# A change to a kernel

A Trainium2 kernel in raw Bass. Each change is traced through the code before it is run; then its result is given, and at the end why.

## The inputs

From the reference program:

~~~python
kernel_name = 'mk_seq_preln_d4_jaxref_r8_9c3d10'
~~~

The reference program's inputs, by name, type and shape:

~~~text
L0_attn_x: float32 [8, 256, 256]
L0_attn_wq: float32 [256, 256]
L0_attn_wk: float32 [256, 256]
L0_attn_wv: float32 [256, 256]
L0_attn_wo: float32 [256, 256]
L0_attn_bo: float32 [256]
L0_ffn_w_gate: float32 [256, 64]
L0_ffn_w_shared_up: float32 [256, 128]
L0_ffn_w_shared_down: float32 [64, 256]
L0_ffn_w_up: float32 [64, 256, 64]
L0_ffn_w_down: float32 [64, 32, 256]
L1_attn_wq: float32 [256, 256]
L1_attn_wk: float32 [256, 256]
L1_attn_wv: float32 [256, 256]
L1_attn_wo: float32 [256, 256]
L1_attn_rel_pos: float32 [127, 8]
L1_ffn_in_gamma: float32 [256]
L1_ffn_in_beta: float32 [256]
L1_ffn_agg_w: float32 [256, 256]
L1_ffn_agg_b: float32 [256]
L1_ffn_pn_gamma: float32 [256]
L1_ffn_pn_beta: float32 [256]
L1_ffn_d1_w: float32 [256, 1024]
L1_ffn_d1_b: float32 [1024]
L1_ffn_d2_w: float32 [1024, 256]
L1_ffn_d2_b: float32 [256]
L1_ffn_bc_w: float32 [256, 256]
L1_ffn_bc_b: float32 [256]
L1_ffn_gate_w: float32 [256, 256]
L1_ffn_gate_b: float32 [256]
L1_ffn_out_gamma: float32 [256]
L1_ffn_out_beta: float32 [256]
L2_attn_wq: float32 [256, 2048]
L2_attn_bq: float32 [2048]
L2_attn_wkv: float32 [256, 1024]
L2_attn_bkv: float32 [1024]
L2_attn_wo: float32 [2048, 256]
L2_ffn_Wsh_up: float32 [2, 256, 128]
L2_ffn_Wsh_down: float32 [2, 128, 256]
L2_ffn_Wrt_up: float32 [16, 256, 128]
L2_ffn_Wrt_down: float32 [16, 128, 256]
L2_ffn_W_router: float32 [256, 16]
L3_attn_Wq: float32 [3072, 256]
L3_attn_Wk: float32 [3072, 256]
L3_attn_Wv: float32 [2048, 256]
L3_attn_Wo: float32 [256, 2048]
L3_ffn_gate_w: float32 [256, 32]
L3_ffn_w_gate: float32 [32, 256, 176]
L3_ffn_w_up: float32 [32, 256, 176]
L3_ffn_w_down: float32 [32, 176, 256]
L3_ffn_sw_gate: float32 [256, 352]
L3_ffn_sw_up: float32 [256, 352]
L3_ffn_sw_down: float32 [352, 256]
~~~

## The kernel

This version passes the check below. Parts that the changes do not touch are left out, as marked.

~~~python
import math
from contextlib import ExitStack
import numpy as np
import concourse.bass as bass
from concourse import mybir
F32 = mybir.dt.float32
F32R = mybir.dt.float32r
BF16 = mybir.dt.bfloat16
I32 = mybir.dt.int32
ALU = mybir.AluOpType
ACT = mybir.ActivationFunctionType
AX = mybir.AxisListType
P = 128
B, S, C = 8, 256, 256
TILES = B * S // P
KT = C // P
QT = S // P
# ... lines 18 to 23 stand in the diff
        return
    eng.wait_ge(sem, value)
class Stage:
    def __init__(self, core):
        self.nc, self.core, self.stack, self.sems = core.nc, core, ExitStack(), []
# ... lines 29 to 36 left out
    def sb(self, name, shape, dtype=F32):
        return self.stack.enter_context(self.nc.sbuf_tensor(self.core.unique(name), shape, dtype))
    def sem(self, name):
        s = self.nc.alloc_semaphore(self.core.unique(name))
        self.sems.append(s)
        return s
class Core:
    def __init__(self, nc, stack):
        self.nc, self.count = nc, 0
        def sb(name, shape, dtype=F32):
            return stack.enter_context(nc.sbuf_tensor(name, shape, dtype))
        self.x = sb("x_sb", [P, TILES, C])
        self.rstd = sb("rstd", [P, TILES])
# ... lines 50 to 55 stand in the diff
                                             for name in ("norm_t_high", "norm_t_low"))
        self.bank = [stack.enter_context(nc.psum_tensor(f"bank{i}", [P, 512], F32)) for i in range(8)]
# ... lines 58 to 60 left out
def load_stage(core, x_in, ident_in):
    nc = core.nc
    with Stage(core) as st:
        loaded, zeroed = st.sem("loaded"), st.sem("zeroed")
        with nc.Block() as block:
            @block.gpsimd
# ... lines 67 to 73 stand in the diff
                sp.dma_start(core.ident[:], ident_in).then_inc(loaded, 16)
# ... lines 75 to 88 left out
def norm_stage(core, early_loads=(), depth=4, eps=1e-5, whole=None, normed=None):
    nc, x = core.nc, core.x
    DEPTH, PART, BY_DVE = depth, 2 * QT, B // 2
    with Stage(core) as st:
# ... lines 93 to 101 left out
        bank = core.bank
        def columns(t, b):
            return t[:, :, b * S:(b + 1) * S]
        with nc.Block() as block:
# ... lines 106 to 110 left out
            def _(pool):
                nc.gpsimd.memset(minus_half[:], -0.5).then_inc(pool_step, 1)
                for n in range(TILES // PART):
                    part = slice(n * PART, (n + 1) * PART)
                    pool.wait_ge(meanvar_ready, (n + 1) * PART)
# ... lines 116 to 203 left out
        self.HG, self.G, self.rope, self.causal, self.scale = heads, groups, rope, causal, scale
# ... lines 205 to 208 left out
        at, self.segment, self.parts = 0, {}, []
        for name, width, s in zip(names, widths, scales):
# ... lines 211 to 213 left out
        self.wo_at, self.width = at, at + heads * C
# ... lines 215 to 224 left out
        self.sums = [i for i, p in enumerate(self.pieces) if p[1]]
def wide_attention_stage(core, cfg, w_in, consts_in):
    nc, x, bank = core.nc, core.x, core.bank
# ... lines 228 to 231 left out
    p_bank, s_bank, t_bank, o_bank, y_bank = bank[0:2], bank[2:4], bank[4], bank[5], bank[6:8]
# ... lines 233 to 247 left out
            zeroed = st.sem("zeroed")
# ... lines 249 to 253 left out
            bias = st.sb("bias", [P, G, HG + 1])
# ... lines 255 to 265 left out
        sums = [st.sb("sums", [P, QT]) for _ in range(2)]
        inv = [st.sb("inv", [P, QT]) for _ in range(2)]
# ... lines 268 to 698 left out
        self.scale = -1 / math.sqrt(self.D)
# ... lines 700 to 708 left out
def narrow_attention_stage(core, cfg, w_in, wo_in, rows_in, table_in, bias_in=None, blanks=None):
    nc, x, bank = core.nc, core.x, core.bank
# ... lines 711 to 713 left out
    W = KT * C
# ... lines 715 to 728 left out
        sums = [st.sb("sums", [P, QT, H]) for _ in range(2)]
        probs = [[st.sb("probs", [P, QT, S]) for _ in range(4)] for _ in range(2)]
        probs_t = [[st.sb("probs_t", [P, NB]) for _ in range(4)] for _ in range(2)]
        inv = st.sb("inv", [P, QT, H])
# ... lines 733 to 741 left out
        zeroed, bias_added = st.sem("zeroed"), st.sem("bias_added")
# ... lines 743 to 1033 left out
    def __init__(self, experts, top, groups, gated, act, router, capacity=None):
        self.E, self.top, self.NG, self.gated, self.act = experts, top, groups, gated, act
        self.router, self.capacity = router, capacity
        self.up = (2 if gated else 1) * KT * P
# ... lines 1038 to 1040 left out
        self.width = self.pick_at + P
def route_stage(core, cfg, w_in, gates_t, consts_in, early_loads):
    nc, bank, E = core.nc, core.bank, cfg.E
    FILL = 8 - cfg.top
    CHUNK = 512
# ... lines 1046 to 1051 left out
        logits_t = [st.sb("logits_t", [E, CHUNK]) for _ in range(2)]
        logits = st.sb("logits", [P, TILES, E])
        scored = st.sb("scored", [P, TILES, E])
# ... lines 1055 to 1058 left out
        total, inv, tile_max = (st.sb(n, [P, TILES]) for n in ("total", "inv", "tile_max"))
        gates = st.sb("gates", [P, TILES, P])
        w_loaded, w_high, w_low = st.sem("w_loaded"), st.sem("w_high"), st.sem("w_low")
        t_done, t_copied = st.sem("t_done"), st.sem("t_copied")
        logits_done, logits_ready = st.sem("logits_done"), st.sem("logits_ready")
        scored_ready, chain, gates_ready = st.sem("scored_ready"), st.sem("chain"), st.sem("gates_ready")
        g_done, g_high, g_low = st.sem("g_done"), st.sem("g_high"), st.sem("g_low")
        shifted_ready = st.sem("shifted_ready")
        if cfg.capacity:
            before = st.sb("before", [P, P])
# ... lines 1069 to 1137 left out
                def after(ins):
                    steps[0] += 1
                    ins.then_inc(chain, 1)
                    dve.wait_ge(chain, steps[0])
                def spread(t, n):
                    return t.rearrange("p (t a) -> p t a", a=1).to_broadcast([P, TILES, n])
# ... lines 1144 to 1219 left out
def experts_stage(core, cfg, w_in, gates_t, staged, w_loaded):
    nc, x, bank, NG = core.nc, core.x, core.bank, cfg.NG
    HALF, STEP = TILES * P // 2, 512
    a_bank, up_bank, pick_bank, y_bank = bank[0:2], bank[2], bank[3], bank[4:8]
    with Stage(core) as st:
# ... lines 1225 to 1260 left out
        with nc.Block() as block:
# ... lines 1262 to 1325 left out
            def _(act):
# ... lines 1327 to 1331 left out
                def work(g):
                    for s in range(2):
# ... lines 1334 to 1339 left out
                        nc.scalar.activation(hidden_parts[s][0][:], hidden[s][:], ACT.Copy).then_inc(hidden_high, 1)
# ... lines 1341 to 1344 left out
            def _(dve):
# ... lines 1346 to 1352 left out
                def add_to_x(c):
                    dve.wait_ge(y_done, c + 1)
                    for i, y in enumerate(y_bank):
                        tile = c * TILES // 2 + 2 * i
                        tiles = x[:, tile:tile + 2, :]
                        ins = nc.vector.tensor_tensor(tiles, y[:].rearrange("p (t c) -> p t c", t=2), tiles, ALU.add)
                    ins.then_inc(y_read, 1)
                def work(g):
                    for s in range(2):
# ... lines 1362 to 1366 left out
                        if cfg.gated:
                            dve.wait_ge(up_done, r + 1)
                            nc.vector.tensor_tensor(hidden[s][:], acted[s][:], up_bank[:], ALU.mult).then_inc(gated_ready, 1)
# ... lines 1370 to 1372 left out
                        nc.vector.tensor_tensor(hidden[s][:], source[:], pick_bank[:], ALU.mult).then_inc(hidden_ready, 1)
# ... lines 1374 to 1383 left out
class SparseExperts:
    def __init__(self, experts, top, hidden, gated, act, router, tiles, shared, sums, crowded):
# ... lines 1386 to 1410 stand in the diff
    def take(self, rows, shape, dtype=F32):
        n = math.prod(shape)
        floats = n if dtype != BF16 else -(-n // 2)
        part = self.tensor[0:rows, self.at:self.at + floats]
        self.at += floats
        if dtype != F32:
            part = part.bitcast(dtype)[:, 0:n]
# ... lines 1418 to 1438 stand in the diff
            self.tile = self.e >= 0
# ... lines 1440 to 1447 left out
    def steps_of(enter, up, turn, leave):
        for first, end in ((0, SHARED), (SHARED, N)):
            for n in range(first, end + 3):
# ... lines 1451 to 1458 stand in the diff
        weights = st.sb("weights", [P, E * W])
        shared = st.sb("shared", [P, max(shared_width, OUT_RING * C)])
        tile_rows = [norm_t[:, i * ROW:(i + 1) * ROW] for i in range(RING)]
        product = [shared[:, i * C:(i + 1) * C] for i in range(OUT_RING)]
        if cfg.crowded:
            rows_at = E * W - TILES * ROW
# ... lines 1465 to 1477 stand in the diff
        chosen = early.take(P, [TILES, E])
        best, slot_best = early.take(P, [TILES, 8]), early.take(P, [TILES, 8])
        total, inv, tile_max = (early.take(P, [TILES]) for _ in range(3))
        earlier = early.take(P, [P])
        earlier_bf, ones_bf = early.take(P, [P], BF16), early.take(P, [P], BF16)
# ... lines 1483 to 1501 stand in the diff
        gate = st.sb("gate", [P, RING])
        x_t = [st.sb("x_t", [P, KT, P]) for _ in range(2)]
        acted = [st.sb("acted", [P, LH]) for _ in range(2)]
# ... lines 1505 to 1511 stand in the diff
        row_normed, rows_ready = st.sem("row_normed"), st.sem("rows_ready")
        dispatched = [st.sem("dispatched") for _ in range(PORTIONS)]
        row_loaded = [st.sem("row_loaded") for _ in range(RING)]
        x_t_done, x_t_copied, gate_ready = st.sem("x_t_done"), st.sem("x_t_copied"), st.sem("gate_ready")
# ... lines 1516 to 1524 stand in the diff
        first_weights = (weights[:, 0:early_weights], weights_in[:, 0:early_weights]) if cfg.crowded else (weights[:], weights_in)
        norm_stage(core, [(router_w[:], router_in, router_loaded)] + [(t[:], source, tables_loaded) for t, source in zip(tables, tables_in)]
                   + [(shared[:, 0:shared_width], shared_in, shared_loaded), (*first_weights, weights_loaded)], whole=norm_kt, normed=normed)
        with nc.Block() as block:
            @block.sync
            def _(sp):
                if cfg.crowded:
                    sp.wait_ge(rows_ready, 1)
# ... lines 1533 to 1562 stand in the diff
                nc.tensor.matmul(count_bank[0:E, 0:P], before_bf[1][:, TILES, :], ones_bf, start=True, stop=True).then_inc(counts_done, 1)
                pe.wait_ge(tiles_ready, 1)
# ... lines 1565 to 1577 stand in the diff
                    for kt in range(KT):
                        ins = nc.tensor.transpose(x_bank[i.e % 2][:, kt * P:(kt + 1) * P], tile_rows[i.e % RING][:, kt * P:(kt + 1) * P],
# ... lines 1580 to 1613 left out
                pe.wait_ge(zeroed, 1)
# ... lines 1615 to 1625 stand in the diff
                    nc.scalar.activation(acted[i.n % 2][:, 0:i.hidden], up_bank[i.n % 2][:, 0:i.hidden], cfg.act)\
                        .then_inc(acted_ready if cfg.gated else hidden_ready, 1)
                def scaled(i):
# ... lines 1629 to 1639 stand in the diff
            def _(dve):
                count = [0]
                def after(ins):
                    count[0] += 1
                    ins.then_inc(chain, 1)
                    dve.wait_ge(chain, count[0])
                def spread(t, n):
                    return t.rearrange("p (t a) -> p t a", a=1).to_broadcast([P, TILES, n])
# ... lines 1648 to 1659 left out
                ins.then_inc(zeroed, 1)
                nc.vector.memset(ones_bf, 1.0)
# ... lines 1662 to 1668 stand in the diff
                    after(nc.vector.memset(group_values[:, :, GROUPS_OF:8], -BIG))
                dve.wait_ge(tables_loaded, 16 * len(tables))
# ... lines 1671 to 1682 stand in the diff
                    choose(group_values, group_replaced, group_chosen, GROUPS_OF, 2)
                    after(nc.vector.tensor_scalar(group_chosen, group_chosen, -MASKED, MASKED, ALU.mult, ALU.add))
# ... lines 1685 to 1702 left out
                dve.wait_ge(scored_ready, 1)
# ... lines 1704 to 1706 left out
                else:
                    after(nc.vector.tensor_tensor(scored, chosen, scored, ALU.mult))
# ... lines 1709 to 1737 stand in the diff
                    nc.vector.scalar_tensor_tensor(picked[:], row[:, SLOTS_AT:SLOTS_AT + E], own_slot[:, i.e:i.e + 1],
                                                   row[:, GATES_AT:GATES_AT + E], ALU.is_equal, ALU.mult,
                                                   accum_out=gate[:, i.e % RING:i.e % RING + 1]).then_inc(gate_ready, 1)
                def gated(i):
                    dve.wait_ge(acted_ready, i.n + 1)
                    need(dve, h_done, i.n - 1)
                    nc.vector.tensor_tensor(hidden[i.n % 2][:, 0:i.hidden], acted[i.n % 2][:, 0:i.hidden],
                                            up_bank[i.n % 2][:, i.hidden:2 * i.hidden], ALU.mult).then_inc(hidden_ready, 1)
# ... lines 1746 to 1750 left out
                def add_shared(i):
# ... lines 1752 to 1781 stand in the diff
    AGG, BC, D1, D2 = 0, KT * C, 2 * KT * C, 2 * KT * C + KT * hidden
    with Stage(core) as st:
# ... lines 1784 to 1786 left out
        rows = st.sb("rows", [B, 6, C])
        columns = st.sb("columns", [P, HB + 2 * KT])
        wide_rows = st.sb("wide_rows", [P, 2, C])
        gate = st.sb("gate", [P, KT, TILES * P])
        last, current, thought, thought_bias = (st.sb(n, [B, C]) for n in ("last", "current", "thought", "thought_bias"))
# ... lines 1792 to 1800 left out
        var_eps, rstd, shift = (st.sb(n, [P, TILES]) for n in ("var_eps", "rstd", "shift"))
        loaded, last_loaded = st.sem("loaded"), st.sem("last_loaded")
        gate_high, gate_low, gate_done, gate_ready = st.sem("gate_high"), st.sem("gate_low"), st.sem("gate_done"), st.sem("gate_ready")
# ... lines 1804 to 1816 left out
        with nc.Block() as block:
# ... lines 1818 to 1940 left out
            def _(dve):
                count = [0]
                def after(ins):
                    count[0] += 1
                    ins.then_inc(chain, 1)
                    dve.wait_ge(chain, count[0])
# ... lines 1947 to 1970 left out
                for n in range(steps):
# ... lines 1972 to 1975 left out
                    nc.vector.tensor_tensor(act_in[:], wide_bank[:, 0:HB * B].rearrange("p (h b) -> p h b", h=HB),
                                            columns[:, 0:HB].rearrange("p (h a) -> p h a", a=1).to_broadcast([P, HB, B]),
                                            ALU.add).then_inc(act_in_ready, 1)
# ... lines 1979 to 1982 left out
                dve.wait_ge(product_done, 2 + 2 * steps)
                nc.vector.tensor_tensor(message_t[:], wide_bank[:, 0:KT * B].rearrange("p (k b) -> p k b", k=KT),
                                        columns[:, HB + KT:HB + 2 * KT].rearrange("p (k a) -> p k a", a=1).to_broadcast([P, KT, B]),
                                        ALU.add).then_inc(message_ready, 1)
# ... lines 1987 to 1999 left out
                def make_shift(b):
                    dve.wait_ge(rstd_ready, b + 1)
                    nc.vector.scalar_tensor_tensor(tiles(shift, b), tiles(meanvar, b)[:, :, 0], -1.0, tiles(rstd, b),
                                                   ALU.mult, ALU.mult).then_inc(shift_ready, 1)
                def finish(b):
# ... lines 2005 to 2009 left out
                    nc.vector.tensor_tensor(tiles(x, b), tiles(x, b), tiles(z, b), ALU.add).then_inc(x_written, 1)
# ... lines 2011 to 2017 left out
def four_layers_kernel(nc, d, out):
    narrow = (NarrowAttention(16, causal=True), NarrowAttention(32, causal=False))
# ... lines 2020 to 2034 stand in the diff
            with Stage(core) as held:
# ... lines 2036 to 2061 left out
    later = np.where(n[None] > n[:, None], np.float32(-MASKED), np.float32(0))
    return np.concatenate([np.zeros((P, P), np.float32), later, np.zeros((P, P), np.float32)], axis=1)
# ... lines 2064 to 2072 left out
    inv = 1.0 / np.float32(10000.0) ** (np.arange(0, 64, 2, dtype=np.float32) / np.float32(64))
# ... lines 2074 to 2076 left out
    scale = np.float32(1 / 8)
# ... lines 2078 to 2095 left out
        blocks.append(np.concatenate(parts, axis=1))
    return np.stack(blocks)
def hidden_groups(ups, down, owner):
    rows = down.shape[0]
    whole = -(-rows // P) * P
# ... lines 2101 to 2104 left out
    for at in range(0, whole, P):
# ... lines 2106 to 2115 left out
    up, down, shared_up, shared_down = get(0, "w_up", "w_down", "w_shared_up", "w_shared_down")
# ... lines 2117 to 2119 left out
def expert_columns(ups, down):
    rows = down.shape[0]
    down = np.concatenate([down, np.zeros((-rows % P, C), down.dtype)])
    return np.concatenate([by_contraction(np.concatenate(ups, axis=1)), by_contraction(down)], axis=1)
def sparse_weights(i):
    up, down, shared_up, shared_down = (i[f"L2_ffn_{n}"] for n in ("Wrt_up", "Wrt_down", "Wsh_up", "Wsh_down"))
    gate_3, up_3, down_3 = (i[f"L3_ffn_{n}"] for n in ("w_gate", "w_up", "w_down"))
    shared_gate_3, shared_up_3, shared_down_3 = (i[f"L3_ffn_{n}"] for n in ("sw_gate", "sw_up", "sw_down"))
    parts = [slice(at, at + 176) for at in (0, 176)]
    return {"experts_2": np.concatenate([expert_columns([up[e]], down[e]) for e in range(16)], axis=1),
# ... lines 2130 to 2142 stand in the diff
    def by_tile(w):
        return w.reshape(KT, P, -1).transpose(1, 0, 2)
    n = np.arange(P)
    bias_2, value_bias_2 = wide_biases_2(i)
    return {
# ... lines 2148 to 2154 left out
        "place_1": head_rows(32)[0], "spread_1": head_rows(32)[1],
# ... lines 2156 to 2164 stand in the diff
        "thought_columns": np.concatenate([thought(w).reshape(-1, P) for w in ("d1_b", "gate_b", "bc_b")]).T,
# ... lines 2166 to 2177 left out
~~~

## The check

Each version is built for the chip and then run in the instruction-level simulator with its race detector on. The run must end, and the outputs must be finite and agree with the reference within bounds. A version can fail by a data race, a semaphore race, a deadlock, NaN or inf, wrong values, a read of memory that it has not written, or a refusal by the build. The simulator fills memory that was never written with NaN and refuses most reads of bytes that still belong to an earlier tile. The race detector takes semaphore waits and drains, with what follows from them, as order. Queue order serves between TensorE's matmuls and transposes, except in the row-tile case below; on another engine it does not order a compute instruction's write after an earlier compute instruction's read, whatever the distance. It also counts as data races, when nothing orders them, two engines on one PSUM bank and 32-partition quadrant, reads included; two matmuls from different row tiles of one tiling mode into one bank and quadrant; and two Pool instructions in which different Q7 cores both read or both write the same 16 partitions, the cores being counted from each operand's start partition. A wait on an engine's compute instruction covers its earlier compute instructions. Most reads of SBUF or PSUM bytes last written under another tensor's name are refused, padding included.

## Change 1, to the kernel above

~~~diff
--- before.py
+++ after.py
@@ -18,6 +18,7 @@
 BIG = 3.0e38
 MASKED = -1.0e30
 BLANK = 336
+BLANK_TILES = 47
 PAIRS = B // 2
 def need(eng, sem, value):
     if isinstance(value, int) and value <= 0:
@@ -50,6 +51,7 @@
         self.shift = sb("shift", [P, TILES])
         self.ident = sb("ident_sb", [P, P])
         self.blank = sb("blank", [P, BLANK])
+        self.blank_ids = sb("blank_ids", [P, BLANK_TILES], I32)
         self.ident_bf = sb("ident_bf", [P, P], BF16)
         self.split = ExitStack()
         self.norm_t_high, self.norm_t_low = (self.split.enter_context(nc.sbuf_tensor(name, [P, KT, TILES * P], F32R))
@@ -67,7 +69,8 @@
             def _(pool):
                 nc.gpsimd.memset(core.blank[:], 0.0).then_inc(zeroed, 1)
                 pool.wait_ge(zeroed, 1)
-                nc.gpsimd.iota(core.blank[:, C:C + 1].bitcast(I32), [[0, 1]], base=TILES * P, channel_multiplier=1)
+                nc.gpsimd.iota(core.blank[:, BLANK - 1:BLANK].bitcast(I32), [[0, 1]], base=TILES * P, channel_multiplier=1)
+                nc.gpsimd.iota(core.blank_ids[:], [[P, BLANK_TILES]], base=2 * TILES * P, channel_multiplier=1)
             @block.sync
             def _(sp):
                 sp.dma_start(core.x[:], x_in).then_inc(loaded, 16)
@@ -1386,25 +1389,38 @@
         self.E, self.top, self.H, self.gated, self.act = experts, top, hidden, gated, act
         self.router, self.tiles, self.shared, self.sums, self.crowded = router, tiles, shared, sums, crowded
         self.width = self.part_width(hidden)
-        self.row = -(-(C + 1 + 2 * experts) // 16) * 16
+        self.copies = 1 if sums else top
+        self.used = C + 1 + 2 * experts if sums else C + 2
+        self.row = -(-(self.used + (1 if sums else 0)) // 16) * 16
+        self.id_at = self.row - 1 if sums else C
+        assert not sums or self.row == BLANK
     def part_width(self, hidden):
         return KT * hidden * (2 if self.gated else 1) + -(-hidden // P) * C
-SUM_ROWS = TILES * P + P
 class Scratch:
     def __init__(self, core, name, cfg):
         self.cfg = cfg
         self.rows = core.nc.dram_tensor(f"rows_{name}", (cfg.tiles * P, cfg.row), F32).ap()
-        self.sums = [core.nc.dram_tensor(f"sums_{name}_{r}", (SUM_ROWS, C), F32).ap() for r in range(cfg.sums)]
+        if cfg.sums:
+            self.results = [core.nc.dram_tensor(f"sums_{name}_{r}", (TILES * P + P, C), F32).ap() for r in range(cfg.sums)]
+        else:
+            self.results = [core.nc.dram_tensor(f"products_{name}", ((cfg.top * TILES + cfg.tiles) * P, C), F32).ap()]
+            assert cfg.top == 2 and cfg.tiles == BLANK_TILES
         self.blank = core.nc.alloc_semaphore(f"blank_{name}")
-        self.WRITES = 1 + cfg.sums
+        self.blank_rows = core.nc.alloc_semaphore(f"blank_rows_{name}")
+        self.WRITES = cfg.sums or 1
 def write_blanks(core, sp, scratch):
     cfg = scratch.cfg
     sp.dma_start(scratch.rows.rearrange("(i p) r -> p i r", p=P),
                  core.blank[:, 0:cfg.row].rearrange("p (a r) -> p a r", a=1).to_broadcast([P, cfg.tiles, cfg.row]))\
-        .then_inc(scratch.blank, 16)
-    for s in scratch.sums:
-        sp.dma_start(s.rearrange("(i p) c -> p i c", p=P),
-                     core.blank[:, 0:C].rearrange("p (a c) -> p a c", a=1).to_broadcast([P, SUM_ROWS // P, C])).then_inc(scratch.blank, 16)
+        .then_inc(scratch.blank_rows, 16)
+    if cfg.sums:
+        for s in scratch.results:
+            sp.dma_start(s.rearrange("(i p) c -> p i c", p=P),
+                         core.blank[:, 0:C].rearrange("p (a c) -> p a c", a=1).to_broadcast([P, TILES + 1, C])).then_inc(scratch.blank, 16)
+    else:
+        sp.wait_ge(scratch.blank_rows, 16)
+        sp.dma_start(scratch.rows[:, cfg.id_at].rearrange("(i p) -> p i", p=P).bitcast(I32), core.blank_ids[:],
+                     allow_slow_non_contiguous=True).then_inc(scratch.blank, 16)
 class Arena:
     def __init__(self, tensor, at):
         self.tensor, self.at = tensor, at
@@ -1418,21 +1434,26 @@
         if len(shape) == 2:
             part = part.rearrange("p (a b) -> p a b", a=shape[0])
         return part
+QUARTERS = 4
+QUARTER = P // QUARTERS
 def sparse_stage(core, cfg, router_in, weights_in, shared_in, tables_in, scratch):
     nc, x, bank, E, H, TOP = core.nc, core.x, core.bank, cfg.E, cfg.H, cfg.top
-    NT, ROW, W, SUMS = cfg.tiles, cfg.row, cfg.width, cfg.sums
+    NT, ROW, W, SUMS, COPIES = cfg.tiles, cfg.row, cfg.width, cfg.sums, cfg.copies
+    MOST = TILES
     FILL = 8 - TOP
     GROUPS_OF = 4 if cfg.router == "limited" else 0
-    SLOTS_AT, GATES_AT = C + 1, C + 1 + E
+    SLOTS_AT, GATES_AT, ID_AT, GATE_AT = C + 1, C + 1 + E, cfg.id_at, C + 1
     RING, OUT_RING = 12, 8
+    LANES = SUMS or OUT_RING
     PORTIONS = 4
-    PT = TILES // PORTIONS
     x_bank, up_bank, h_bank, y_bank = bank[0:2], bank[2:4], bank[4:6], bank[6:8]
-    logits, count_bank, place_bank = bank[0][:, 0:TILES * E].rearrange("p (t e) -> p t e", t=TILES), bank[0], bank[1][:, 0:TILES * E]
+    logits_bank, back_bank, place_bank, count_bank, number_bank = bank[0], bank[1], bank[2][:, 0:TILES * E], bank[3], bank[0]
     LH = max(H, max(cfg.shared))
     KL = -(-LH // P)
     shared_at = [sum(cfg.part_width(h) for h in cfg.shared[:i]) for i in range(len(cfg.shared))]
     shared_width = sum(cfg.part_width(h) for h in cfg.shared)
+    sends = [(t, k) for k in range(TOP) for t in range(TILES)] if COPIES > 1 else [(t, k) for t in range(TILES) for k in range(TOP)]
+    PART = len(sends) // PORTIONS
     class Item:
         def __init__(self, n):
             self.n, self.e = n, n - len(cfg.shared) * TILES
@@ -1451,8 +1472,8 @@
                 for work, at in ((enter, n), (up, n - 1), (turn, n - 2), (leave, n - 3)):
                     if work and first <= at < end:
                         work(Item(at))
-    def added_before(e):
-        return 16 * (e // SUMS)
+    def landed(e):
+        return 16 * (e // LANES + 1)
     with Stage(core) as st:
         norm_t = st.sb("norm_t", [P, KT * TILES * P])
         norm_kt = norm_t[:].rearrange("p (k t) -> p k t", k=KT)
@@ -1465,13 +1486,15 @@
             early_weights = (rows_at // W - cfg.crowded) * W
             early, late = Arena(weights, early_weights), Arena(weights, rows_at)
         else:
-            early, late = Arena(st.sb("routing", [P, 6 * 1024]), 0), Arena(st.sb("token_rows", [P, TILES * ROW]), 0)
-        in_weights = min(SUMS, E * W // (TILES * C))
-        sums = [weights[:, i * TILES * C:(i + 1) * TILES * C].rearrange("p (t c) -> p t c", t=TILES) for i in range(in_weights)]
-        sums += [st.sb("sums", [P, TILES, C])[:] for _ in range(in_weights, SUMS)]
+            early, late = Arena(st.sb("routing", [P, 7 * 1024]), 0), Arena(st.sb("token_rows", [P, COPIES * TILES * ROW]), 0)
+        RESULTS = SUMS or TOP
+        assert RESULTS * TILES * C <= E * W
+        results = [weights[:, i * TILES * C:(i + 1) * TILES * C].rearrange("p (t c) -> p t c", t=TILES) for i in range(RESULTS)]
         room = Arena(late.tensor, late.at)
         normed = [room.take(P, [QT, C]) for _ in range(4)]
-        rows = late.take(P, [TILES, ROW])
+        rows = [late.take(P, [TILES, ROW]) for _ in range(COPIES)]
+        logits_t = early.take(P, [4 * P])
+        logits = early.take(P, [TILES, E])
         scored = early.take(P, [TILES, E])
         padded = early.take(P, [TILES, E + FILL])
         replaced = early.take(P, [TILES, E + FILL])
@@ -1483,19 +1506,23 @@
         chosen_bf = early.take(P, [TILES, E], BF16)
         before_bf = [early.take(P, [TILES + 1, E], BF16) for _ in range(2)]
         below_bf = early.take(E, [TILES + 1, E], BF16)
-        steps, below = early.take(E, [TILES]), early.take(E, [2, E])
-        over, tiles_of = early.take(E, [TILES]), early.take(E, [1])
+        steps, below = early.take(E, [MOST]), early.take(E, [2, E])
+        over, tiles_of = early.take(E, [MOST]), early.take(E, [1])
         tiles_bf = early.take(E, [P], BF16)
         past, past_bf, numbers = early.take(E, [1]), early.take(E, [NT], BF16), early.take(E, [NT])
         if GROUPS_OF:
             group_values = early.take(P, [TILES, 8 + 6])
             group_replaced = early.take(P, [TILES, 8 + 6])
             group_chosen = early.take(P, [TILES, GROUPS_OF])
+        if SUMS:
+            slots, gates = rows[0][:, :, SLOTS_AT:SLOTS_AT + E], rows[0][:, :, GATES_AT:GATES_AT + E]
+        else:
+            slots, gates, own = (early.take(P, [TILES, E]) for _ in range(3))
         if cfg.crowded:
             assert early.at <= rows_at and late.at <= E * W
-        router_w = st.sb("router_w", [P, KT, E])
+        router_w = st.sb("router_w", [P, KT, QUARTER])
         own_slot = st.sb("own_slot", [P, NT])
-        token = st.sb("token", [P, TILES], I32)
+        token = st.sb("token", [P, COPIES * TILES], I32)
         expert_at = st.sb("expert_at", [1, NT], I32)
         slot = st.sb("slot", [P, TILES, 8], I32)
         picked = st.sb("picked", [P, E])
@@ -1505,7 +1532,7 @@
         hidden = [st.sb("hidden", [P, KL * P]) for _ in range(2)] if cfg.gated else acted
         hidden_t = [st.sb("hidden_t", [P, KL, P]) for _ in range(2)]
         router_loaded, tables_loaded, weights_loaded = st.sem("router_loaded"), st.sem("tables_loaded"), st.sem("weights_loaded")
-        logits_done, padded_ready = st.sem("logits_done"), st.sem("padded_ready")
+        logits_done, logits_copied, back_done, logits_ready = (st.sem(n) for n in ("logits_done", "logits_copied", "back_done", "logits_ready"))
         shifted_ready, scored_ready, chain, chosen_ready = st.sem("shifted_ready"), st.sem("scored_ready"), st.sem("chain"), st.sem("chosen_ready")
         counts_done, tiles_ready, places_done = st.sem("counts_done"), st.sem("tiles_ready"), st.sem("places_done")
         past_ready, numbers_done, expert_ready = st.sem("past_ready"), st.sem("numbers_done"), st.sem("expert_ready")
@@ -1516,9 +1543,9 @@
         up_done, acted_ready, hidden_ready = st.sem("up_done"), st.sem("acted_ready"), st.sem("hidden_ready")
         h_done, h_copied, y_done = st.sem("h_done"), st.sem("h_copied"), st.sem("y_done")
         shared_added, product_ready = st.sem("shared_added"), st.sem("product_ready")
-        added = [st.sem("added") for _ in range(SUMS)]
-        sums_loaded = [st.sem("sums_loaded") for _ in range(SUMS)]
-        zeroed, sum_added = st.sem("zeroed"), st.sem("sum_added")
+        added = [st.sem("added") for _ in range(LANES)]
+        results_loaded = [st.sem("results_loaded") for _ in range(RESULTS)]
+        zeroed, result_added = st.sem("zeroed"), st.sem("result_added")
         shared_loaded = st.sem("shared_loaded")
         WEIGHT_LOADS = 1 + (1 + PORTIONS if cfg.crowded else 0)
         tables = (earlier, steps, below, numbers, own_slot, token)
@@ -1533,30 +1560,40 @@
                     sp.wait_ge(expert_ready, 1)
                     sp.dma_start(weights[:, early_weights:rows_at], weights_in[:, early_weights:rows_at]).then_inc(weights_loaded, 16)
                 for i in range(PORTIONS):
-                    sp.wait_ge(dispatched[i], 16 * TOP * PT)
+                    sp.wait_ge(dispatched[i], 16 * PART)
                     if cfg.crowded:
-                        at = slice(rows_at + i * PT * ROW, rows_at + (i + 1) * PT * ROW)
+                        at = slice(rows_at + i * TILES // PORTIONS * ROW, rows_at + (i + 1) * TILES // PORTIONS * ROW)
                         sp.dma_start(weights[:, at], weights_in[:, at]).then_inc(weights_loaded, 16)
                 sp.wait_ge(up_done, SHARED)
                 for e in range(NT):
                     if e >= RING:
-                        sp.wait_ge(added[(e - RING) % SUMS], added_before(e - RING) + 16)
+                        sp.wait_ge(added[(e - RING) % LANES], landed(e - RING))
                     sp.dma_start(tile_rows[e % RING], scratch.rows[e * P:(e + 1) * P, :]).then_inc(row_loaded[e % RING], 16)
                 sp.wait_ge(y_done, N)
-                for e in range(NT - SUMS, NT):
-                    r = e % SUMS
-                    sp.wait_ge(added[r], added_before(e) + 16)
-                    sp.dma_start(sums[r], scratch.sums[r][0:TILES * P, :].rearrange("(p t) c -> p t c", p=P)).then_inc(sums_loaded[r], 16)
+                if SUMS:
+                    for e in range(NT - SUMS, NT):
+                        r = e % SUMS
+                        sp.wait_ge(added[r], landed(e))
+                        sp.dma_start(results[r], scratch.results[r][0:TILES * P, :].rearrange("(p t) c -> p t c", p=P)).then_inc(results_loaded[r], 16)
+                else:
+                    for e in range(NT - LANES, NT):
+                        sp.wait_ge(added[e % LANES], landed(e))
+                    for k in range(TOP):
+                        sp.dma_start(results[k], scratch.results[0][k * TILES * P:(k + 1) * TILES * P, :].rearrange("(p t) c -> p t c", p=P))\
+                            .then_inc(results_loaded[k], 16)
             @block.tensor
             def _(pe):
                 pe.wait_ge(router_loaded, 16)
-                for t in range(TILES):
-                    for kt in range(KT):
-                        ins = nc.tensor.matmul(logits[:, t, :], norm_kt[:, kt, t * P:(t + 1) * P], router_w[:, kt, :],
-                                               start=(kt == 0), stop=(kt == KT - 1))
+                for kt in range(KT):
+                    for g in range(QUARTERS):
+                        ins = nc.tensor.matmul(logits_bank[g * QUARTER:(g + 1) * QUARTER, :], router_w[:, kt, :],
+                                               norm_kt[:, kt, g * 4 * P:(g + 1) * 4 * P], start=(kt == 0), stop=(kt == KT - 1))
                 ins.then_inc(logits_done, 1)
+                pe.wait_ge(logits_copied, 1)
+                for j in range(4):
+                    ins = nc.tensor.transpose(back_bank[:, j * P:(j + 1) * P], logits_t[:, j * P:(j + 1) * P], core.ident[:])
+                ins.then_inc(back_done, 1)
                 pe.wait_ge(chosen_ready, 1)
-                pe.wait_ge(scored_ready, 1)
                 chosen_row, before_row, below_row = (t.rearrange("p t e -> p (t e)") for t in (chosen_bf, before_bf[1], below_bf))
                 nc.tensor.matmul(place_bank, earlier_bf, chosen_row, start=True, stop=False)
                 nc.tensor.matmul(place_bank, ones_bf, before_row[:, 0:TILES * E], start=False, stop=False)
@@ -1565,13 +1602,13 @@
                 nc.tensor.matmul(place_bank, tiles_bf, below_row[:, 0:TILES * E], start=False, stop=True).then_inc(places_done, 1)
                 nc.tensor.matmul(count_bank[0:E, P:P + 1], below_bf[:, TILES, :], tiles_bf[:, 0:1], start=True, stop=True).then_inc(places_done, 1)
                 pe.wait_ge(past_ready, 1)
-                nc.tensor.matmul(count_bank[0:1, 2 * P:2 * P + NT], ones_bf[0:E, 0:1], past_bf, start=True, stop=True).then_inc(numbers_done, 1)
+                nc.tensor.matmul(number_bank[0:1, 0:NT], ones_bf[0:E, 0:1], past_bf, start=True, stop=True).then_inc(numbers_done, 1)
                 def transpose_rows(i):
                     if not i.tile:
                         return
                     if i.e == 0:
                         pe.wait_ge(expert_ready, 1)
-                        pe.wait_ge(rows_ready, 1)
+                        pe.wait_ge(rows_ready, COPIES)
                         pe.wait_ge(weights_loaded, 16 * WEIGHT_LOADS)
                     pe.wait_ge(row_loaded[i.e % RING], 16 * (i.e // RING + 1))
                     need(pe, x_t_copied, i.e - 1)
@@ -1615,11 +1652,18 @@
                 steps_of(transpose_rows, up, transpose_hidden, down)
             @block.scalar
             def _(act):
-                act.wait_ge(shifted_ready, 1)
-                nc.scalar.activation(scored, scored, ACT.Exp if cfg.router == "softmax" else ACT.Sigmoid).then_inc(scored_ready, 1)
-                for t in range(TILES):
-                    nc.scalar.activation(rows[:, t, 0:C], x[:, t, :], ACT.Identity, bias=core.shift[:, t:t + 1],
-                                         scale=core.rstd[:, t:t + 1]).then_inc(row_normed, 1)
+                act.wait_ge(logits_done, 1)
+                nc.scalar.activation(logits_t, logits_bank[:], ACT.Copy).then_inc(logits_copied, 1)
+                if cfg.router == "softmax":
+                    act.wait_ge(shifted_ready, 1)
+                    nc.scalar.activation(scored, scored, ACT.Exp).then_inc(scored_ready, 1)
+                else:
+                    act.wait_ge(logits_ready, 1)
+                    nc.scalar.activation(scored, logits, ACT.Sigmoid).then_inc(scored_ready, 1)
+                for k in range(COPIES):
+                    for t in range(TILES):
+                        nc.scalar.activation(rows[k][:, t, 0:C], x[:, t, :], ACT.Identity, bias=core.shift[:, t:t + 1],
+                                             scale=core.rstd[:, t:t + 1]).then_inc(row_normed, 1)
                 def activate(i):
                     act.wait_ge(up_done, i.n + 1)
                     need(act, hidden_ready if cfg.gated else h_done, i.n - 1)
@@ -1629,11 +1673,15 @@
                     if not i.tile:
                         return
                     act.wait_ge(y_done, i.n + 1)
-                    act.wait_ge(gate_ready, i.e + 1)
+                    if SUMS:
+                        act.wait_ge(gate_ready, i.e + 1)
+                        scale = gate[:, i.e % RING:i.e % RING + 1]
+                    else:
+                        act.wait_ge(row_loaded[i.e % RING], 16 * (i.e // RING + 1))
+                        scale = tile_rows[i.e % RING][:, GATE_AT:GATE_AT + 1]
                     if i.e >= OUT_RING:
-                        act.wait_ge(added[(i.e - OUT_RING) % SUMS], added_before(i.e - OUT_RING) + 16)
-                    nc.scalar.activation(product[i.e % OUT_RING], y_bank[i.n % 2][:, 0:C], ACT.Copy, scale=gate[:, i.e % RING:i.e % RING + 1])\
-                        .then_inc(product_ready, 1)
+                        act.wait_ge(added[(i.e - OUT_RING) % LANES], landed(i.e - OUT_RING))
+                    nc.scalar.activation(product[i.e % OUT_RING], y_bank[i.n % 2][:, 0:C], ACT.Copy, scale=scale).then_inc(product_ready, 1)
                 act.wait_ge(zeroed, 1)
                 steps_of(None, activate, None, scaled)
             @block.vector
@@ -1662,7 +1710,9 @@
                 nc.vector.memset(before_bf[0][:, 0, :], 0.0)
                 nc.vector.memset(before_bf[1][:, 0, :], 0.0)
                 nc.vector.memset(picked[:], 0.0)
-                nc.vector.memset(rows[:, :, GATES_AT + E:ROW], 0.0)
+                for r in rows:
+                    nc.vector.memset(r[:, :, cfg.used:ROW], 0.0)
+                    nc.vector.memset(r[:, :, C:C + 1], 0.0)
                 nc.vector.memset(padded, BIG)
                 if GROUPS_OF:
                     after(nc.vector.memset(group_values, BIG))
@@ -1671,12 +1721,14 @@
                 nc.vector.tensor_copy(earlier_bf, earlier)
                 nc.vector.tensor_copy(below_bf[:, 0:TILES, :], below[:, 0:1, :].to_broadcast([E, TILES, E]))
                 after(nc.vector.tensor_copy(below_bf[:, TILES, :], below[:, 1, :]))
-                dve.wait_ge(logits_done, 1)
+                dve.wait_ge(back_done, 1)
+                copied = nc.vector.tensor_copy(logits.rearrange("p (g j) e -> p g j e", g=QUARTERS),
+                                            back_bank[:].rearrange("p (j g e) -> p g j e", j=4, g=QUARTERS)[:, :, :, 0:E])
+                copied.then_inc(logits_ready, 1)
+                dve.wait_ge(logits_ready, 1)
                 if cfg.router == "softmax":
                     after(nc.vector.tensor_reduce(tile_max, logits, AX.X, ALU.max))
                     nc.vector.tensor_tensor(scored, logits, spread(tile_max, E), ALU.subtract).then_inc(shifted_ready, 1)
-                else:
-                    nc.vector.tensor_copy(scored, logits).then_inc(shifted_ready, 1)
                 if GROUPS_OF:
                     after(nc.vector.tensor_reduce(group_values[:, :, 0:GROUPS_OF], logits.rearrange("p t (g n) -> p t g n", g=GROUPS_OF),
                                                   AX.X, ALU.max))
@@ -1709,29 +1761,41 @@
                     after(nc.vector.tensor_reduce(total, scored, AX.X, ALU.add))
                 after(nc.vector.reciprocal(inv, total))
                 dve.wait_ge(counts_done, 1)
-                after(nc.vector.tensor_tensor(over, count_bank[0:E, 0:1].to_broadcast([E, TILES]), steps, ALU.is_gt))
+                after(nc.vector.tensor_tensor(over, count_bank[0:E, 0:1].to_broadcast([E, MOST]), steps, ALU.is_gt))
                 after(nc.vector.tensor_reduce(tiles_of, over, AX.X, ALU.add))
                 nc.vector.tensor_copy(tiles_bf, tiles_of.to_broadcast([E, P])).then_inc(tiles_ready, 1)
-                nc.vector.tensor_tensor(rows[:, :, GATES_AT:GATES_AT + E], scored, spread(inv, E), ALU.mult)
-                nc.vector.tensor_copy(rows[:, :, C:C + 1].bitcast(I32), token[:].rearrange("p (t a) -> p t a", a=1))
+                nc.vector.tensor_tensor(gates, scored, spread(inv, E), ALU.mult)
+                for k in range(COPIES):
+                    nc.vector.tensor_copy(rows[k][:, :, ID_AT:ID_AT + 1].bitcast(I32),
+                                          token[:, k * TILES:(k + 1) * TILES].rearrange("p (t a) -> p t a", a=1))
                 dve.wait_ge(places_done, 2)
-                slots = rows[:, :, SLOTS_AT:SLOTS_AT + E]
                 after(nc.vector.scalar_tensor_tensor(slots, place_bank.rearrange("p (t e) -> p t e", t=TILES), 1.0, chosen, ALU.add, ALU.mult))
                 for t in range(TILES):
                     ins = nc.vector.max(slot_best[:, t, :], slots[:, t, :])
                 after(ins)
-                nc.vector.tensor_scalar(slot[:], slot_best, -1.0, None, ALU.add).then_inc(rows_ready, 1)
+                ins = nc.vector.tensor_scalar(slot[:], slot_best, -1.0, None, ALU.add)
+                if SUMS:
+                    ins.then_inc(rows_ready, 1)
+                else:
+                    for k in range(TOP):
+                        after(nc.vector.tensor_tensor(own, slots, slot_best[:, :, k:k + 1].to_broadcast([P, TILES, E]), ALU.is_equal))
+                        after(nc.vector.tensor_tensor(own, own, gates, ALU.mult))
+                        nc.vector.tensor_reduce(rows[k][:, :, GATE_AT:GATE_AT + 1].rearrange("p t a -> p (t a)"), own, AX.X, ALU.add)\
+                            .then_inc(rows_ready, 1)
+                        if k + 1 < TOP:
+                            dve.wait_ge(rows_ready, k + 1)
                 after(nc.vector.tensor_copy(past, count_bank[0:E, P:P + 1]))
                 nc.vector.tensor_tensor(past_bf, numbers, past.to_broadcast([E, NT]), ALU.is_ge).then_inc(past_ready, 1)
                 dve.wait_ge(numbers_done, 1)
-                nc.vector.tensor_scalar(expert_at[:], count_bank[0:1, 2 * P:2 * P + NT], float(E - 1), float(W), ALU.min, ALU.mult)\
-                    .then_inc(expert_ready, 1)
+                nc.vector.tensor_scalar(expert_at[:], number_bank[0:1, 0:NT], float(E - 1), float(W), ALU.min, ALU.mult).then_inc(expert_ready, 1)
                 def copy_rows(i):
                     if not i.tile:
                         return
                     dve.wait_ge(x_t_done, i.e + 1)
                     need(dve, up_done, i.n - 1)
                     nc.vector.tensor_copy(x_t[i.e % 2][:], x_bank[i.e % 2][:, 0:C].rearrange("p (k t) -> p k t", k=KT)).then_inc(x_t_copied, 1)
+                    if not SUMS:
+                        return
                     row = tile_rows[i.e % RING]
                     dve.wait_ge(row_loaded[i.e % RING], 16 * (i.e // RING + 1))
                     need(dve, gate_ready, i.e)
@@ -1752,30 +1816,32 @@
                     if i.tile:
                         return
                     dve.wait_ge(y_done, i.n + 1)
-                    dve.wait_ge(row_normed, i.t + 1)
+                    dve.wait_ge(row_normed, (COPIES - 1) * TILES + i.t + 1)
                     need(dve, shared_added, i.n)
                     nc.vector.tensor_tensor(x[:, i.t, :], y_bank[i.n % 2][:, 0:C], x[:, i.t, :], ALU.add).then_inc(shared_added, 1)
                 steps_of(copy_rows, gated if cfg.gated else None, copy_hidden, add_shared)
-                for n, e in enumerate(range(NT - SUMS, NT)):
-                    dve.wait_ge(sums_loaded[e % SUMS], 16)
+                for n, r in enumerate([e % SUMS for e in range(NT - SUMS, NT)] if SUMS else range(TOP)):
+                    dve.wait_ge(results_loaded[r], 16)
                     need(dve, shared_added, SHARED)
-                    need(dve, sum_added, n)
-                    nc.vector.tensor_tensor(x[:], x[:], sums[e % SUMS], ALU.add).then_inc(sum_added, 1)
+                    need(dve, result_added, n)
+                    nc.vector.tensor_tensor(x[:], x[:], results[r], ALU.add).then_inc(result_added, 1)
             @block.gpsimd
             def _(pool):
+                pool.wait_ge(scratch.blank_rows, 16)
                 pool.wait_ge(scratch.blank, 16 * scratch.WRITES)
-                pool.wait_ge(rows_ready, 1)
-                for t in range(TILES):
-                    pool.wait_ge(row_normed, t + 1)
-                    for k in range(TOP):
-                        nc.gpsimd.indirect_dma_start(scratch.rows, bass.IndirectOffsetOnAxis(slot[:, t, k:k + 1], 0), rows[:, t, :], None)\
-                            .then_inc(dispatched[t // PT], 16)
+                for n, (t, k) in enumerate(sends):
+                    copy = k if COPIES > 1 else 0
+                    pool.wait_ge(rows_ready, copy + 1)
+                    pool.wait_ge(row_normed, copy * TILES + t + 1)
+                    nc.gpsimd.indirect_dma_start(scratch.rows, bass.IndirectOffsetOnAxis(slot[:, t, k:k + 1], 0), rows[copy][:, t, :], None)\
+                        .then_inc(dispatched[n // PART], 16)
                 for e in range(NT):
                     pool.wait_ge(product_ready, e + 1)
-                    need(pool, added[e % SUMS], added_before(e))
-                    nc.gpsimd.indirect_dma_start(
-                        scratch.sums[e % SUMS], bass.IndirectOffsetOnAxis(tile_rows[e % RING][:, C:C + 1].bitcast(I32), 0),
-                        product[e % OUT_RING], None, compute_op=ALU.add).then_inc(added[e % SUMS], 16)
+                    if SUMS:
+                        need(pool, added[e % LANES], landed(e) - 16)
+                    ids = tile_rows[e % RING][:, ID_AT:ID_AT + 1].bitcast(I32)
+                    nc.gpsimd.indirect_dma_start(scratch.results[e % len(scratch.results)], bass.IndirectOffsetOnAxis(ids, 0), product[e % OUT_RING], None,
+                                                 compute_op=ALU.add if SUMS else ALU.bypass).then_inc(added[e % LANES], 16)
 def thought_stage(core, w_in, gate_w_in, rows_in, columns_in, wide_rows_in, steps=4, hidden=1024, eps=1e-6):
     nc, x, bank = core.nc, core.x, core.bank
     HB = hidden // P
@@ -2020,15 +2086,15 @@
     wide = {2: WideAttention(4, 4, shared_kv=True, rope=False, causal=True, scale=1 / math.sqrt(P)),
             3: WideAttention(2, 8, shared_kv=False, rope=True, causal=False, scale=1 / math.sqrt(P))}
     experts = {0: Experts(64, 6, d["experts_0"].shape[0], True, ACT.Silu, "sigmoid", capacity=128)}
-    sparse = {2: SparseExperts(16, 2, 128, False, ACT.Gelu, "softmax", 47, (256,), 4, 0),
-              3: SparseExperts(32, 6, 176, True, ACT.Silu, "limited", 127, (176, 176), 3, 4)}
+    sparse = {2: SparseExperts(16, 2, 128, False, ACT.Gelu, "softmax", 47, (256,), 0, 0),
+              3: SparseExperts(32, 6, 176, True, ACT.Silu, "limited", 127, (176, 176), 3, 5)}
     with ExitStack() as stack:
         core = Core(nc, stack)
         scratch = {layer: Scratch(core, layer, cfg) for layer, cfg in sparse.items()}
         load_stage(core, d["x"], d["ident"])
         def sparse_feed_forward(layer):
             sparse_stage(core, sparse[layer], d[f"router_{layer}"], d[f"experts_{layer}"], d[f"shared_{layer}"],
-                         [d["earlier"], d[f"steps_{layer}"], d[f"below_{layer}"], d[f"numbers_{layer}"], d[f"own_slot_{layer}"], d["token"]],
+                         [d["earlier"], d[f"steps_{layer}"], d[f"below_{layer}"], d[f"numbers_{layer}"], d[f"own_slot_{layer}"], d[f"token_{layer}"]],
                          scratch[layer])
         def feed_forward(layer):
             cfg, weights = experts[layer], d[f"experts_{layer}"]
@@ -2130,13 +2196,15 @@
             "shared_2": expert_columns([flat(shared_up)], shared_down.reshape(-1, C)),
             "experts_3": np.concatenate([expert_columns([gate_3[e], up_3[e]], down_3[e]) for e in range(32)], axis=1),
             "shared_3": np.concatenate([expert_columns([shared_gate_3[:, at], shared_up_3[:, at]], shared_down_3[at]) for at in parts], axis=1),
-            **slot_tables(2, 16, 47), **slot_tables(3, 32, 127)}
-def slot_tables(layer, experts, tiles):
+            **slot_tables(2, 16, 47, 2), **slot_tables(3, 32, 127, 1)}
+def slot_tables(layer, experts, tiles, copies):
     e, n = np.arange(experts), np.arange(P)
+    token = np.arange(copies)[None, :, None] * (TILES * P) + np.arange(TILES)[None, None] + n[:, None, None] * TILES
     return {f"steps_{layer}": np.broadcast_to(np.arange(TILES, dtype=np.float32) * P, (experts, TILES)),
             f"below_{layer}": np.stack([(e[:, None] < e) * np.float32(P), (e[:, None] <= e) * np.float32(1)], axis=1).astype(np.float32),
             f"numbers_{layer}": np.broadcast_to(np.arange(tiles, dtype=np.float32), (experts, tiles)),
-            f"own_slot_{layer}": (np.arange(tiles)[None] * P + n[:, None] + 1).astype(np.float32)}
+            f"own_slot_{layer}": (np.arange(tiles)[None] * P + n[:, None] + 1).astype(np.float32),
+            f"token_{layer}": token.reshape(P, -1).astype(np.int32)}
 def layouts(i):
     def thought(n):
         return i[f"L1_ffn_{n}"]
@@ -2156,9 +2224,8 @@
         "relative_1": relative_table(i["L1_attn_rel_pos"]),
         "attention_2": wide_weights_2(i), "bias_2": bias_2, "value_bias_2": value_bias_2, "position": position_encoding(),
         "attention_3": wide_weights_3(i), "rotation": rotation_table(),
-        "router_0": by_tile(i["L0_ffn_w_gate"]), "router_2": by_tile(i["L2_ffn_W_router"]), "router_3": by_tile(i["L3_ffn_gate_w"]),
+        "router_0": by_tile(i["L0_ffn_w_gate"]), "router_2": by_tile(np.pad(i["L2_ffn_W_router"], ((0, 0), (0, 16)))), "router_3": by_tile(i["L3_ffn_gate_w"]),
         **expert_weights(i), **sparse_weights(i),
-        "token": (np.arange(TILES)[None] + n[:, None] * TILES).astype(np.int32),
         "thought_w": np.concatenate([by_contraction(thought(w)) for w in ("agg_w", "bc_w", "d1_w", "d2_w")], axis=1),
         "thought_gate_w": by_tile(thought("gate_w")),
         "thought_rows": np.broadcast_to(np.stack([thought(w) for w in ("in_gamma", "in_beta", "agg_b", "pn_gamma", "pn_beta", "d2_b")]), (B, 6, C)),
~~~

### Trace

1. The diff, hunk by hunk.
- `BLANK_TILES = 47`; `core.blank_ids` [128, 47] I32, 188 bytes per partition.
- `load_stage`: blank id moves to column 335; a second iota fills `blank_ids`.
- `SparseExperts`/`Scratch`/`write_blanks`: new row layout, `products` DRAM tensor, `blank_rows` semaphore, id DMA.
- `sparse_stage`: `COPIES`, `LANES`, `sends`; banks reassigned (logits 0, back 1, place 2, count 3, number 0); arena and `results`.
- Sync: `PART`, `landed`, result loads. Tensor: four column tiles, transposes, `scored_ready` wait removed.
- Scalar: logits copy, sigmoid from `logits`, two row copies, gate from the row. Vector: PSUM copy of logits, separate gates. Pool: reordered sends, plain scatter in layer 2.
- Host: crowded 4 becomes 5, sums 4 becomes 0, `token_{layer}`, padded `router_2`.

2. Row layout. `TILES` = 16. Layer 2: used 258, row 272, id 256, gate 257. Layer 3: used 321, row ceil(322/16)*16 = 336 = `BLANK`, id 335, slots 257..288, gates 289..320. Is every column written before dispatch? Layer 2: ACT 0..255, id 256, reduce 257, memset 258..271. Layer 3: memset 256 and 321..335, slots, gates, id. Complete; the memset/id overlap on Vector is separated by several `after` waits.

3. Blank ids. The iota gives 4096 + 128j + p, last 4096 + 46*128 + 127 = 10111; `products` has (32+47)*128 = 10112 rows. In bounds and unique. `sp.wait_ge(scratch.blank_rows, 16)` orders the blank rows before the id write, both sides being I32, so no cast on the hardware queue. Layer 2 `WRITES` = 1 and one DMA raises `blank`; layer 3 has 3 and 3. Pool waits for both semaphores. The two iotas write different tensors, each core its own partitions; the ordering of `blank_ids` to the later stage rests on the end of the load block, whose lines are partly left out.

4. Space. Layer 3: W = 704+512 = 1216, E*W = 38912, `rows_at` = 33536, `early_weights` = (27-5)*1216 = 26752. Early contents: 1536 (logits_t, logits, scored) + 1088 + 512 + 256 + 48 + 128 + 128 + 256 + 544 + 272 + 16 + 64 + 16 + 1 + 64 + 1 + 64 + 127 + 512 = 5633; 32385 ≤ 33536. Late ends at 38912 exactly. Layer 2: early is about 4049 of 7168; results 2*4096 = 8192 = E*W. Its tensors grow 15 KiB and 4 KiB, but two outside sums of 16 KiB each go. The assertions hold.

5. Router matmuls. `logits_bank[g*32:(g+1)*32, :]`, M = 32, N = 512, starts at 0, 32, 64, 96: legal column-tile starts. Do four open groups in one bank clear each other? The Trainium skill's PSUM page has `first_mm` clear only the written quadrants of the bank, and each g has its own quadrant; kt = 1 adds to its own. K = 128 everywhere, so there is one row tile. `router_2` is padded to 32 columns, so all 128 partitions are finite.

6. Transposed layout. `back_bank[q, j*128+g*32+e]` is token g*512+j*128+q, tile 4g+j. The Vector rearrange `(j g e) -> p g j e` into `(g j) e` matches. Sequence: `logits_done`, ACT copy, `logits_copied`, PE, `back_done`, Vector copy, `logits_ready`. Sigmoid waits for `logits_ready`; softmax still has `shifted_ready`. No cycle.

7. Bank reuse. Shared items write `up_bank` = banks 2 and 3, now also place and count. Can PE overwrite them before Vector reads? The place read is followed by `after`, and the `past` read by `after`, then `past_ready`; PE waits for `past_ready` before the number matmul and so before `steps_of`. Bank 0: ACT's read precedes `logits_copied`, which PE awaited. Tile transposes into banks 0 and 1 wait for `expert_ready`, after the number read. The removed PE `scored_ready` wait protected no present reader: ACT reads only SBUF there, and `chosen_ready` follows Vector's reads of bank 1.

8. Count bank: `over` reads column 0 after `counts_done`; PE writes column 128 after `tiles_ready`, which comes after that read. Ordered.

9. Layer 2 gates. `own` is built with `after`, multiplied with `after`, reduced into `rows[0]`; `dve.wait_ge(rows_ready, 1)` precedes reuse for k = 1. `slot` is written before the first reduce, so Pool's wait for `rows_ready` covers it. Slots of the two choices are distinct and positive, so equality picks one expert. The output `"p t a -> p (t a)"` merges a stride-272 dimension with a size-one dimension; the addresses are well defined, though how the builder merges it is not shown.

10. Sends. Layer 2: 32 sends, `PART` = 8, n = 0 is (0,0), n = 16 is (0,1) needing `row_normed` 17, n = 31 needs 32. Layer 3: 96/4 = 24, tile-major, so portion i frees tiles 4i..4i+3; the slice `i*16//4*336` matches. `add_shared` waits for 16+t+1, after both ACT reads of x tile t.

11. Scatter lanes in layer 2. Pool drops its wait; can two DMAs share one lane? At e = 8 ACT waits for `added[0]` ≥ 16 before making product 8, and Pool waits for product 9 ready; so one per lane. Sync at e = 12 waits for `added[4]` ≥ 16; at e = 46, for lane 34%8 = 2 at 80. At the end e = 39..46 covers all lanes: lane 7 at 80, lane 6 at 96. Unordered scatters hit different rows, as token ids k*2048+16p+t and blank ids are unique.

12. Result read. Rows 0..4095 are all written, since each (token, k) has a slot; `(p t) c` matches 16p+t. The load into `weights` follows `y_done` N. Vector adds serially by `result_added`.

13. ACT's gate operand: `tile_rows[...][:, 257:258]`, after `row_loaded` at 16*(e//12+1). Reload waits for `added` of that tile, which follows this read through `product_ready`. Twelve rows take 3264 of 4096 floats.

14. Removed Vector row reads in layer 2 leave `gate_ready` unraised, and ACT no longer waits for it there. In layer 3 old id column 256 is zero and unread; `ids` uses 335.

15. Weighing. No race, shortage or miscount was found. The riskiest access is the shared up matmul into banks 2 and 3, closed by `pe.wait_ge(past_ready, 1)`. What remains is builder acceptance of the merged and bitcast access patterns. The forecast is a pass.

Verdict before the run: it passes the check (chance of passing: 77 in 100).

### Result

The version passed the check. It also gave the right result on a Trainium2 chip.

## Why change 1 passed

A near version failed with a data race:

~~~text
RaceCondition: Single-core race (core 0)
WRITE(products_2) without proper synchronization with prior op WRITE(products_2) that updates added_515 to 16, but this WRITE only waited on added_515 >= 0. Both are SDMA packets (numbered per (queue, engine) ring, over the whole run, in the order their producers registered them): prior is packet #34 on SWDGE queue 0 (qPoolDynamic) engine 13; current is packet #36 on SWDGE queue 0 (qPoolDynamic) engine 13: same ring (engine 13), but no packet from #34 up to (not including) #36 carries DMB or WB, and a bit on the later packet itself orders nothing before it. Remedy: DMB or WB on the earlier pac [cut]
[cut]
~~~

From that version to this one (the hunks that bear on the fault; 2 others are left out):

~~~diff
--- before.py
+++ after.py
@@ -19,4 +19,5 @@
 MASKED = -1.0e30
 BLANK = 336
+BLANK_TILES = 47
 PAIRS = B // 2
 def need(eng, sem, value):
@@ -51,4 +52,5 @@
         self.ident = sb("ident_sb", [P, P])
         self.blank = sb("blank", [P, BLANK])
+        self.blank_ids = sb("blank_ids", [P, BLANK_TILES], I32)
         self.ident_bf = sb("ident_bf", [P, P], BF16)
         self.split = ExitStack()
@@ -68,6 +70,6 @@
                 nc.gpsimd.memset(core.blank[:], 0.0).then_inc(zeroed, 1)
                 pool.wait_ge(zeroed, 1)
-                for at, rows in ((C, 2), (BLANK - 1, 1)):
-                    nc.gpsimd.iota(core.blank[:, at:at + 1].bitcast(I32), [[0, 1]], base=rows * TILES * P, channel_multiplier=1)
+                nc.gpsimd.iota(core.blank[:, BLANK - 1:BLANK].bitcast(I32), [[0, 1]], base=TILES * P, channel_multiplier=1)
+                nc.gpsimd.iota(core.blank_ids[:], [[P, BLANK_TILES]], base=2 * TILES * P, channel_multiplier=1)
             @block.sync
             def _(sp):
@@ -1402,16 +1404,22 @@
             self.results = [core.nc.dram_tensor(f"sums_{name}_{r}", (TILES * P + P, C), F32).ap() for r in range(cfg.sums)]
         else:
-            self.results = [core.nc.dram_tensor(f"products_{name}", (cfg.top * TILES * P + P, C), F32).ap()]
+            self.results = [core.nc.dram_tensor(f"products_{name}", ((cfg.top * TILES + cfg.tiles) * P, C), F32).ap()]
+            assert cfg.top == 2 and cfg.tiles == BLANK_TILES
         self.blank = core.nc.alloc_semaphore(f"blank_{name}")
-        self.WRITES = 1 + cfg.sums
+        self.blank_rows = core.nc.alloc_semaphore(f"blank_rows_{name}")
+        self.WRITES = cfg.sums or 1
 def write_blanks(core, sp, scratch):
     cfg = scratch.cfg
     sp.dma_start(scratch.rows.rearrange("(i p) r -> p i r", p=P),
                  core.blank[:, 0:cfg.row].rearrange("p (a r) -> p a r", a=1).to_broadcast([P, cfg.tiles, cfg.row]))\
-        .then_inc(scratch.blank, 16)
+        .then_inc(scratch.blank_rows, 16)
     if cfg.sums:
         for s in scratch.results:
             sp.dma_start(s.rearrange("(i p) c -> p i c", p=P),
                          core.blank[:, 0:C].rearrange("p (a c) -> p a c", a=1).to_broadcast([P, TILES + 1, C])).then_inc(scratch.blank, 16)
+    else:
+        sp.wait_ge(scratch.blank_rows, 16)
+        sp.dma_start(scratch.rows[:, cfg.id_at].rearrange("(i p) -> p i", p=P).bitcast(I32), core.blank_ids[:],
+                     allow_slow_non_contiguous=True).then_inc(scratch.blank, 16)
 class Arena:
     def __init__(self, tensor, at):
~~~

The easiest place to break is the layer 2 scatter into `products_2`. Pool waits for a lane only `if SUMS:`, so with sums 0 neighbouring scatters have no order between them. The message supplies the rule: two unordered DMA writes to the same bytes are a race. The Trainium skill's DMA page agrees that one engine or queue does not order two DMAs; the completion semaphore does.

The writes therefore need disjoint rows. Token ids k*2048 + 16p + t are unique. Unused slots keep their blank id, and `nc.gpsimd.iota(core.blank_ids[:], [[P, BLANK_TILES]], base=2 * TILES * P, channel_multiplier=1)` gives slot p of tile j the id 4096 + 128j + p, up to 10111 of 10112 rows. `sp.wait_ge(scratch.blank_rows, 16)` places these ids after the blank fill.

The near version filled column `C` with 4096 + p alone, and `products` had only 4224 rows, so slot p named the same row in every tile. Its message reports WRITE(products_2) against WRITE(products_2), with `added_515 >= 0` as the only wait. It does not name the tiles; padding slots of two tiles are the likely pair. In the old kernel those shared rows were safe because `need(pool, added[e % SUMS], added_before(e))` serialised each sums tensor.

The trace in hindsight. One detail of step 11 is false: at e = 12 Sync waits for `added[0]` ≥ 16, not `added[4]`, because the lane is `(e - RING) % LANES` = 0. The conclusion stands, since that is the lane of tile 0, whose ring slot is reloaded. Step 11 decided it: it asked what orders the scatters once Pool's wait goes, and closed it with "different rows, as token ids k*2048+16p+t and blank ids are unique", using the range from step 3. The rest of the recount agrees: early arena 5633 and 32385 ≤ 33536 in layer 3, 4049 in layer 2, waits of 80 and 96 at the end. The pass settles the builder doubts of steps 9 and 15 about merged and bitcast patterns. Step 3's order of `blank_ids` rested on the left-out end of the load block, and step 7's remark on `chosen_ready` on left-out lines. Step 15 named the reuse of banks 2 and 3 as riskiest, while the near version broke at the blank rows.

To carry over. When serialised accumulating scatters become plain scatters without a wait between them, check that every index of every scatter is unique, those of padding slots included.
